# Transposing each user block and computing its router logits in one set of PE matmuls against a joined identity and gate matrix

A Trainium2 kernel in raw Bass, reviewed for correctness before it was run.

## The reference

~~~python
import numpy as np
import jax
import jax.numpy as jnp
def _softmax(x, axis=-1):
    return jax.nn.softmax(x, axis=axis)
def _gelu(x):
    return jax.nn.gelu(x, approximate=True)
def _silu(x):
    return jax.nn.silu(x)
def _sigmoid(x):
    return jax.nn.sigmoid(x)
def _layernorm(x, axis=-1, eps=1e-05):
    m = jnp.mean(x, axis=axis, keepdims=True)
    v = jnp.var(x, axis=axis, keepdims=True)
    return (x - m) / jnp.sqrt(v + eps)
def _scatter_add(tgt, idx, src, axis=0):
    return tgt.at[idx].add(src)
def _segment_sum(src, seg, n):
    return jax.ops.segment_sum(src, seg, n)
kernel_name = 'mk_adj_ffn_d1_adj_r2_4bbfc5'
def setup_inputs(seed: int=0):
    np.random.seed(seed)
    _w = jnp.asarray
    def _rec_inputs():
        import jax
        import jax.numpy as jnp
        _gk = jax.random.key(seed)
        x = -8.776e-05 + 1 * jax.random.normal(jax.random.fold_in(_gk, 1), (10000, 128), jnp.float32)
        _a = jax.random.bernoulli(jax.random.fold_in(_gk, 2), 0.0016, (10000, 10000))
        _a = jnp.logical_or(_a, jnp.eye(10000, dtype=bool))
        _af = _a.astype(jnp.float32)
        _af = _af * jax.random.uniform(jax.random.fold_in(_gk, 3), (10000, 10000), jnp.float32, 0.05, 1)
        adj = _af
        return (x, adj)
    x, adj = _rec_inputs()
    def _L0_gnn_setup():
        import jax, jax.numpy as jnp
        import numpy as np
        N_USER = 10000
        N_ITEM = 10000
        HID = 128
        key = jax.random.key(seed)
        k1, k2, k3, k4, k5, k6, k7 = jax.random.split(key, 7)
        scale = 1.0 / np.sqrt(HID)
        return {'user_feat': jax.random.normal(k1, (N_USER, HID), dtype=jnp.float32), 'item_feat': jax.random.normal(k2, (N_ITEM, HID), dtype=jnp.float32), 'adj': jax.random.uniform(k3, (N_USER, N_ITEM), dtype=jnp.float32), 'W_item': jax.random.uniform(k4, (HID, HID), dtype=jnp.float32, minval=-scale, maxval=scale), 'b_item': jax.random.uniform(k5, (HID,), dtype=jnp.float32, minval=-scale, maxval=scale), 'W_user': jax.random.uniform(k6, (HID, HID), dtype=jnp.float32, minval=-scale, maxval=scale), 'b_user': jax.random.uniform(k7, (HID,), dtype=jnp.float32, minval=-scale, maxval=scale)}
    _L0_gnn_all = _L0_gnn_setup()
    _L0_gnn_in = {k: v for k, v in _L0_gnn_all.items() if k in ('item_feat', 'W_item', 'b_item', 'W_user', 'b_user')}
    del _L0_gnn_all
    def _L0_ffn_setup():
        import math
        import jax, jax.numpy as jnp
        import numpy as np
        CAPACITY_FACTOR = 1.25
        key = jax.random.key(seed)
        ks = jax.random.split(key, 5)
        B, L, D, F, E = (8, 4096, 128, 512, 8)
        h = jax.random.normal(ks[0], (B, L, D), dtype=jnp.float32)
        gate_w = jax.random.normal(ks[1], (D, E), dtype=jnp.float32) * 0.02
        gate_b = jnp.zeros((E,), dtype=jnp.float32)
        w1 = jax.random.normal(ks[2], (E, D, F), dtype=jnp.float32) * (1.0 / math.sqrt(D))
        b1 = jnp.zeros((E, F), dtype=jnp.float32)
        w2 = jax.random.normal(ks[3], (E, F, D), dtype=jnp.float32) * (1.0 / math.sqrt(F))
        b2 = jnp.zeros((E, D), dtype=jnp.float32)
        return {'h': h, 'gate_w': gate_w, 'gate_b': gate_b, 'w1': w1, 'b1': b1, 'w2': w2, 'b2': b2}
    _L0_ffn_all = _L0_ffn_setup()
    _L0_ffn_in = {k: v for k, v in _L0_ffn_all.items() if k in ('gate_w', 'gate_b', 'w1', 'b1', 'w2', 'b2')}
    del _L0_ffn_all
    return {'x': x, 'adj': adj, 'L0_gnn_item_feat': _L0_gnn_in['item_feat'], 'L0_gnn_W_item': _L0_gnn_in['W_item'], 'L0_gnn_b_item': _L0_gnn_in['b_item'], 'L0_gnn_W_user': _L0_gnn_in['W_user'], 'L0_gnn_b_user': _L0_gnn_in['b_user'], 'L0_ffn_gate_w': _L0_ffn_in['gate_w'], 'L0_ffn_gate_b': _L0_ffn_in['gate_b'], 'L0_ffn_w1': _L0_ffn_in['w1'], 'L0_ffn_b1': _L0_ffn_in['b1'], 'L0_ffn_w2': _L0_ffn_in['w2'], 'L0_ffn_b2': _L0_ffn_in['b2']}
def reference(x, adj, L0_gnn_item_feat, L0_gnn_W_item, L0_gnn_b_item, L0_gnn_W_user, L0_gnn_b_user, L0_ffn_gate_w, L0_ffn_gate_b, L0_ffn_w1, L0_ffn_b1, L0_ffn_w2, L0_ffn_b2):
    import jax
    import jax.numpy as jnp
    def _L0_gnn_ref(user_feat, item_feat, adj, W_item, b_item, W_user, b_user):
        import jax, jax.numpy as jnp
        import numpy as np
        N_USER = 10000
        N_ITEM = 10000
        HID = 128
        h = item_feat @ W_item.T + b_item
        b = user_feat @ W_user.T + b_user
        return jax.nn.relu(adj @ h + b)
    def _L0_ffn_ref(h, gate_w, gate_b, w1, b1, w2, b2):
        import math
        import jax, jax.numpy as jnp
        import numpy as np
        CAPACITY_FACTOR = 1.25
        B, L, D = h.shape
        E = gate_w.shape[1]
        T = B * L
        C = max(1, math.ceil(CAPACITY_FACTOR * T / E))
        x = h.reshape(T, D)
        logits = x @ gate_w + gate_b
        probs = jax.nn.softmax(logits, axis=-1)
        idx = jnp.argmax(probs, axis=-1)
        prb = jnp.take_along_axis(probs, idx[:, None], axis=1)[:, 0]
        one_hot = jax.nn.one_hot(idx, E, dtype=jnp.float32)
        pos = (jnp.cumsum(one_hot, axis=0) * one_hot).sum(-1).astype(jnp.int32) - 1
        kept = pos < C
        pos_safe = jnp.where(kept, pos, C)
        buf = jnp.zeros((E, C, D), dtype=h.dtype).at[idx, pos_safe].set(x, mode='drop')
        hmid = jax.nn.relu(jnp.einsum('ecd,edf->ecf', buf, w1) + b1[:, None, :])
        ybuf = jnp.einsum('ecf,efd->ecd', hmid, w2) + b2[:, None, :]
        pos_g = jnp.minimum(pos, C - 1)
        y_tok = ybuf[idx, pos_g] * (prb * kept)[:, None]
        y = y_tok.reshape(B, L, D)
        y = jnp.nan_to_num(y, nan=0.0, posinf=10000.0, neginf=-10000.0)
        return y
    x = x + _L0_gnn_ref(_layernorm(x, axis=-1), L0_gnn_item_feat, adj, L0_gnn_W_item, L0_gnn_b_item, L0_gnn_W_user, L0_gnn_b_user)
    x = x + _L0_ffn_ref(_layernorm(x, axis=-1)[None], L0_ffn_gate_w, L0_ffn_gate_b, L0_ffn_w1, L0_ffn_b1, L0_ffn_w2, L0_ffn_b2)[0]
    return x
_drawn_inputs = setup_inputs
def setup_inputs(seed=0):
    import zlib
    import numpy as np
    out = dict(_drawn_inputs(seed))
    spreads = {'L0_ffn_gate_b': (0.0, 0.1), 'L0_ffn_b1': (0.0, 0.8), 'L0_ffn_b2': (0.0, 0.797)}
    factors = {}
    for name, (base, spread) in spreads.items():
        noise = np.random.default_rng([zlib.crc32(name.encode()), seed]).standard_normal(out[name].shape)
        drawn = base * np.exp(spread * noise) if base else spread * noise
        out[name] = jnp.asarray(drawn.astype(out[name].dtype))
    for name, factor in factors.items():
        out[name] = (out[name] * factor).astype(out[name].dtype)
    return out
~~~

## The kernel before

This version passed the check below.

Parts that the change does not touch are left out, as marked.

~~~python
from contextlib import ExitStack
import concourse.bass as bass
from concourse import mybir
ALU = mybir.AluOpType
ACT = mybir.ActivationFunctionType
AX = mybir.AxisListType
F32 = mybir.dt.float32
F32R = mybir.dt.float32r
U32 = mybir.dt.uint32
HID = 128
USERS = 10000
ITEMS = 10000
TILES = 4
TP = 125
BLOCK = TILES * TP
BLOCKS = USERS // BLOCK
FULL = ITEMS // 128
REM = ITEMS - FULL * 128
PACK = 3 * REM
CHUNKS = FULL + 1
SIZES = [4] * 19 + [3]
GROUPS = len(SIZES)
FIRST = [sum(SIZES[:g]) for g in range(GROUPS)]
GMAX = max(SIZES)
RAW = 10
HI_RING = 4
PER_RAW = GROUPS // RAW
PEEL = 4
COUNTED = BLOCKS - 3
EARLY = 2
assert sum(SIZES) == CHUNKS and GMAX <= 4 and BLOCKS * BLOCK == USERS
EXPERTS = 8
FF = 512
FC = FF // 128
CAP = -(-5 * USERS // (4 * EXPERTS))
SLOT_P = 98
UNIT = 4 * SLOT_P
UNITS_E = -(-CAP // UNIT)
SLOTS_E = UNITS_E * UNIT
SLOTS = EXPERTS * SLOTS_E
UNITS = EXPERTS * UNITS_E
RUN = 14
RUNS = SLOTS_E // RUN
EDGE = EXPERTS * RUN
assert SLOTS_E % RUN == 0 and max(RUNS, EDGE) <= TP
BODY = 2 * UNITS_E
LAG_IN, LAG_MID, LAG_Y, LAG_OUT = 1, 2, 3, 4
YRING = 4
REC = 132
C_GATE, C_RSTD, C_NB, C_TOK = 128, 129, 130, 131
NO_TOKEN = 16384
assert COUNTED * BLOCK > EXPERTS * EARLY * UNIT
BEYOND = 1.0e6
ALL_OF_17 = (BLOCKS // 2 - 1) * TILES * 16
ALL_LANDED = BLOCKS // 2 * TILES * 16
EPS = 1e-5
CLIP = 1.0e4
W2 = FC * HID + FC + 1
COLS = {}
_at = 0
for _name, _n in (("ident", 128), ("tri", TP), ("rev", TILES * EXPERTS), ("tok", 2 * TILES),
                  ("w_user", HID), ("gate_w", EXPERTS), ("gate_b", TILES * EXPERTS),
                  ("run_at", 1), ("run_no", EXPERTS), ("edge_of", EXPERTS),
                  ("starts", RUNS), ("edge_no", 1), ("edge_at", 1), ("b_user", 1),
                  ("expert_no", EXPERTS), ("unit_end", BODY)):
    COLS[_name] = (_at, _at + _n)
    _at += _n
NCONST = _at
def build(nc, adj_m, adj_r, items_t, x, x_t, consts, item_consts, w1, w2, rec_d, out):
    ctx = ExitStack()
    with ctx:
        def sb(name, shape, dt=F32):
            return ctx.enter_context(nc.sbuf_tensor(name, shape, dt))
        def sem(name):
            return ctx.enter_context(nc.semaphore(name))
        cst = sb("cst", [128, NCONST])
        def const(name, rows=128):
            a, b = COLS[name]
            return cst[0:rows, a:b]
        ident = const("ident")
        h_hi = sb("h_hi", [128, CHUNKS * HID], F32R)
        h_at = nc.sbuf_base
        h_lo = sb("h_lo", [128, CHUNKS * HID], F32R)
        h_raw = nc.alloc_sbuf_tensor_at("h_raw", [128, CHUNKS * HID], F32, offset=h_at)
        raw_at = nc.sbuf_base
        raw = sb("raw", [128, RAW, GMAX * BLOCK])
        a_lo = nc.alloc_sbuf_tensor_at("a_lo", [128, RAW, GMAX * BLOCK], F32R, offset=raw_at)
        a_hi = sb("a_hi", [128, HI_RING, GMAX * BLOCK], F32R)
        zeros = h_raw[:, 0:RUN * REC]
        xb = sb("xb", [TP, TILES, HID])
        xT = sb("xT", [128, BLOCK])
        rows = sb("rows", [TP, TILES, HID])
        colsT = sb("colsT", [128, BLOCK])
        gnn = sb("gnn", [128, BLOCK])
        w_item, b_item = gnn[:, 0:HID], gnn[:, HID:2 * HID]
        late = sb("late", [128, 2 * TILES * REC])
        rec = late[0:TP, :].rearrange("p (q j c) -> p q j c", q=2, j=TILES)
        items = late[:, 0:2 * GMAX * HID].rearrange("p (r n) -> p r n", r=2)
        ones = sb("ones", [TP, TP])
# ... lines 100 to 110 left out
        carrier_pool = sb("carrier_pool", [TP, 3])
        lg = sb("lg", [TP, TILES, EXPERTS])
        lgm = sb("lgm", [TP, TILES, EXPERTS])
        mx = sb("mx", [TP, TILES])
# ... lines 115 to 157 left out
        hm = tail(128, 2, FC, UNIT)
        def in_h_lo(at, n):
            return h_lo[:, at:at + 2 * n].rearrange("p (r n) -> p r n", r=2)
        SORT_AT = 16 * HID
        w1_hi, w1_lo = in_h_lo(SORT_AT, FF), in_h_lo(SORT_AT + 2 * FF, FF)
        x2q_hi, x2q_lo = in_h_lo(SORT_AT + 4 * FF, UNIT), in_h_lo(SORT_AT + 4 * FF + 2 * UNIT, UNIT)
        FFN_HIGH = (SORT_AT + 4 * FF + 4 * UNIT - 1) // (GMAX * HID) + 1
        assert FFN_HIGH <= GROUPS - HI_RING
        yT = tail(128, 2, UNIT)
        y, ypos, yneg, ymask = (tail(SLOT_P, 1, 4 * HID) for _ in range(4))
        yout = tail(SLOT_P, YRING, 4, HID)
        order = sb("order", [1, EXPERTS], U32)
        landed_at = sb("landed_at", [1, BODY], U32)
        bank = [ctx.enter_context(nc.psum_tensor(f"bank{i}", [128, 512], F32)) for i in range(8)]
        acc = bank[0:2]
        ps_gnn, ps_x, _, ps_h0, ps_h1 = bank[2:7]
        ps_logit, ps_logit_last = (t[0:TP, 2 * EXPERTS:(2 + TILES) * EXPERTS].rearrange("p (j e) -> p j e", j=TILES)
                                   for t in (bank[4], bank[7]))
        ps_count = bank[7][0:TP, 0:EXPERTS]
        ps_total = bank[7][0:TP, EXPERTS:2 * EXPERTS]
        ps_h = [ps_h0, ps_h1]
        ps_mid = [bank[0], bank[2], bank[3], bank[1]]
        ps_in, ps_y, ps_out = bank[4], bank[5], bank[6]
        consts_loaded = sem("consts_loaded")
        zeros_set = sem("zeros_set")
        total_done = sem("total_done")
        clear_runs_ready = sem("clear_runs_ready")
        clear_edge_ready = sem("clear_edge_ready")
        runs_cleared = sem("runs_cleared")
        edges_cleared = sem("edges_cleared")
        scattered = [sem(f"scattered{i}") for i in range(2)]
        passed_on = [sem(f"passed_on{i}") for i in range(2)]
        set_up = sem("set_up")
# ... lines 191 to 205 left out
        xl_ready = sem("xl_ready")
        xl_turned = sem("xl_turned")
        xlT_ready = sem("xlT_ready")
        users_done = sem("users_done")
        xT_loaded = sem("xT_loaded")
        gate_mean_set = sem("gate_mean_set")
        gate_mean_done = sem("gate_mean_done")
        gate_centred = sem("gate_centred")
        gnn_ready = sem("gnn_ready")
        x1T_ready = sem("x1T_ready")
        x1_turned = sem("x1_turned")
        x1_ready = sem("x1_ready")
        var_ready = sem("var_ready")
        rstd_ready = sem("rstd_ready")
        norm_ready = sem("norm_ready")
        logits_done = sem("logits_done")
        shifted = sem("shifted")
        exp_done = sem("exp_done")
        run_ready = sem("run_ready")
        count_done = sem("count_done")
        slots_ready = sem("slots_ready")
        dve_chain = sem("dve_chain")
        dve_unused_chain = sem("dve_unused_chain")
        x_chain_done = sem("x_chain_done")
        x1_chain_done = sem("x1_chain_done")
        weights_loaded = [sem(f"weights_loaded{i}") for i in range(2)]
        recq_loaded = [sem(f"recq_loaded{i}") for i in range(BODY)]
        x2q_ready = sem("x2q_ready")
        x2q_turned = sem("x2q_turned")
        x2q_hi_ready = sem("x2q_hi_ready")
        x2q_lo_ready = sem("x2q_lo_ready")
# ... lines 237 to 249 left out
        sent = [sem(f"sent{i}") for i in range(YRING)]
        class Chain:
            def __init__(self, eng, s, per):
                self.eng, self.s, self.per, self.n, self.base = eng, s, per, 0, 0
            def round(self, r):
                assert self.n in (0, self.per), (self.n, self.per)
                self.n, self.base = 0, r * self.per
            def did(self, ins):
                ins.then_inc(self.s, 1)
                self.n += 1
            def link(self, ins):
                self.did(ins)
                self.eng.wait_ge(self.s, self.base + self.n)
# ... lines 263 to 279 left out
        def has(at, lag, first=EARLY):
            return at is None or first <= at - lag < UNITS
        def is_last(b, of=1):
            return isinstance(b, int) and b >= BLOCKS - of
        def group_cols(g):
# ... lines 285 to 298 left out
        def _(sp):
# ... lines 300 to 324 left out
            def pack_h():
# ... lines 326 to 328 left out
                sp.dma_start(h_hi[2 * REM:PACK, cols].bitcast(F32), h_hi[0:REM, cols].bitcast(F32)).then_inc(h_packed, 16)
            sp.dma_start(cst[:, :], consts).then_inc(consts_loaded, 16)
            sp.dma_start(gnn[:, 0:2 * HID], item_consts).then_inc(consts_loaded, 16)
            load_items(0)
            load_items(1)
# ... lines 334 to 362 left out
            def store_last_x1():
                sp.wait_ge(x1_ready, BLOCKS)
                sp.dma_start(out[(BLOCKS - 1) * BLOCK:USERS, :].rearrange("(p j) d -> p j d", j=TILES),
                             rec[:, 1, :, 0:HID]).then_inc(stored, 16)
            sp.wait_ge(lo_used, (BLOCKS - 1) * GROUPS + RAW + weight_slots)
            load_weights(0)
# ... lines 369 to 383 left out
        def _(act):
# ... lines 385 to 393 left out
            def h_high(g):
                act.wait_ge(h_biased, g + 1)
                a, n = FIRST[g] * HID, SIZES[g] * HID
                m = n - HID if g == GROUPS - 1 else n
                last = nc.scalar.copy(h_hi[:, a:a + m], h_raw[:, a:a + m])
                if m < n:
                    last = nc.scalar.copy(h_hi[0:REM, a + m:a + n], h_raw[0:REM, a + m:a + n])
                last.then_inc(h_hi_ready, 1)
            def high(b, g):
                act.wait_ge(raw_loaded[g % RAW], loads(b, g))
                if not isinstance(b, int) or b > 0 or g >= HI_RING:
                    act.wait_ge(hi_used, b * GROUPS + g - HI_RING + 1)
                    act.wait_ge(lo_ready, b * GROUPS + g - HI_RING + 1)
                if g == HI_RING - 1 and (not isinstance(b, int) or b > 0):
                    act.wait_ge(lo_used, b * GROUPS)
                m, n = full_cols(g), group_cols(g)
                last = nc.scalar.copy(a_hi[:, g % HI_RING, 0:m], raw[:, g % RAW, 0:m])
                if m < n:
                    last = nc.scalar.copy(a_hi[0:PACK, g % HI_RING, m:n], raw[0:PACK, g % RAW, m:n])
                last.then_inc(hi_ready, 1)
            def take_gnn(n, q):
                act.wait_ge(lo_used, (n + 1) * GROUPS)
                if not isinstance(n, int) or n > 0:
                    act.wait_ge(logits_done, n)
                    act.wait_ge(x1_turned, n)
                nc.scalar.activation(gnn[:, 0:BLOCK], acc[q][:, 0:BLOCK], ACT.Relu,
                                     bias=const("b_user")).then_inc(gnn_ready, 1)
            def take_x1(n, q, pairs):
                act.wait_ge(x1_turned, n + 1)
                if not isinstance(n, int) or n > 1:
                    act.wait_ge(scattered[q], pairs * (TILES * 16))
                    act.wait_ge(passed_on[q], pairs * (TILES * 16))
                turned = ps_out if is_last(n) else ps_gnn
                nc.scalar.copy(rec[:, q, :, 0:HID],
                               turned[0:TP, :].rearrange("p (j d) -> p j d", j=TILES)).then_inc(x1_ready, 1)
            def normalize_x(b):
                act.wait_ge(x_norm, b + 1)
                if not isinstance(b, int) or b > 0:
                    act.wait_ge(xl_turned, b)
                for j in range(TILES):
                    last = nc.scalar.activation(rows[:, j, :], xb[:, j, :], ACT.Identity,
                                                scale=xrs[:, j:j + 1], bias=xnb[:, j:j + 1])
                last.then_inc(xl_ready, 1)
            def take_xl(b):
                act.wait_ge(xl_turned, b + 1)
                if not isinstance(b, int) or b > 0:
                    act.wait_ge(users_done, b)
                nc.scalar.copy(colsT[:, :], ps_x[:, 0:BLOCK]).then_inc(xlT_ready, 1)
            def exps(m):
                act.wait_ge(shifted, m + 1)
                nc.scalar.activation(ex[:, :, :], lgm[:, :, :], ACT.Exp).then_inc(exp_done, 1)
            def body(i, q):
                b = i * 2 + q
                fixed = isinstance(b, int)
                for g in range(GROUPS):
                    high(b, g)
# ... lines 450 to 455 left out
                    if g == 7 and (not fixed or b > 1):
                        exps(b - 2)
                    if g == 8 and not is_last(b):
                        act.wait_ge(xl_ready, b + 1)
                        load_x(i + q, 1 - q)
# ... lines 461 to 478 left out
            def split_w1(i, k):
                e = i * 2 + k // UNITS_E
                act.wait_ge(weights_loaded[k // UNITS_E], (i + 1) * 32)
                if not isinstance(i, int):
                    act.wait_ge(mid_done, (e - 1) * (UNITS_E * FC))
                nc.scalar.copy(w1_hi[:, k // UNITS_E, :], wb1[:, k // UNITS_E, :]).then_inc(w1_hi_ready, 1)
            def normalize_slots(i, k):
                n = i * BODY + k
# ... lines 487 to 494 left out
            def slots_high(i, k):
                n = i * BODY + k
                act.wait_ge(x2q_turned, n + 1)
                if not isinstance(i, int) or n >= 2:
                    act.wait_ge(mid_done, (n - 1) * FC)
                nc.scalar.copy(x2q_hi[:, k % 2, :], ps_in[:, 0:UNIT]).then_inc(x2q_hi_ready, 1)
            def take_mid(i, k):
                n = i * BODY + k
# ... lines 503 to 508 left out
            def take_y(i, k):
                n = i * BODY + k
                act.wait_ge(y_done, n + 1)
                if not isinstance(i, int) or n >= 2:
                    act.wait_ge(y_turned, n - 1)
                nc.scalar.activation(yT[:, k % 2, :], ps_y[:, 0:UNIT], ACT.Identity,
# ... lines 515 to 528 left out
            def step(i, k, at):
                if has(at, 0) and k % UNITS_E == 0:
                    split_w1(i, k)
                if has(at, LAG_IN):
                    slots_high(i, k - LAG_IN)
                if has(at, 0, EARLY + 1):
                    normalize_slots(i, k)
                if has(at, LAG_MID):
                    take_mid(i, k - LAG_MID)
                if has(at, LAG_Y):
                    take_y(i, k - LAG_Y)
            steps(act, step)
        @block.vector
        def _(dve):
            v = nc.vector
            chain = Chain(dve, dve_chain, 22)
            x_chain = Chain(dve, x_chain_done, 2)
            x1_chain = Chain(dve, x1_chain_done, 2)
            unused_chain = Chain(dve, dve_unused_chain, 9)
            rev = const("rev", TP).rearrange("p (j e) -> p j e", j=TILES)
            gate_b = const("gate_b", TP).rearrange("p (j e) -> p j e", j=TILES)
            def each(t):
                return t[:, :].unsqueeze(2).broadcast_to([TP, TILES, EXPERTS])
            def h_bias(g):
                dve.wait_ge(h_product, g + 1)
                n, a = SIZES[g], FIRST[g] * HID
                m = n - 1 if g == GROUPS - 1 else n
                last = v.tensor_tensor(h_raw[:, a:a + m * HID].rearrange("p (c d) -> p c d", d=HID),
                                       ps_h[g % 2][:, 0:m * HID].rearrange("p (c d) -> p c d", d=HID),
                                       b_item.unsqueeze(1).broadcast_to([128, m, HID]), ALU.add)
                if m < n:
                    last = v.tensor_tensor(h_raw[0:REM, a + m * HID:a + n * HID], ps_h[g % 2][0:REM, m * HID:n * HID],
                                           b_item[0:REM, :], ALU.add)
                last.then_inc(h_biased, 1)
            def h_low(g):
                dve.wait_ge(h_hi_ready, g + 1)
                a, n = FIRST[g] * HID, SIZES[g] * HID
                m = n - HID if g == GROUPS - 1 else n
                last = v.tensor_tensor(h_lo[:, a:a + m], h_raw[:, a:a + m], h_hi[:, a:a + m].bitcast(F32), ALU.subtract)
                if m < n:
# ... lines 569 to 580 left out
            def variance(rows_of, stats, means, out_var, own_chain, done):
# ... lines 582 to 585 left out
                for j in range(TILES):
                    last = v.bn_aggr(means[:, j, :], stats[:, j, :])
                own_chain.link(last)
                v.tensor_scalar(out_var[:, :].unsqueeze(2), means[:, :, 1:2], EPS, None,
                                ALU.add).then_inc(done, 1)
# ... lines 591 to 595 left out
            def x_offset(b):
                dve.wait_ge(x_rstd, b + 1)
                if not isinstance(b, int) or b > 0:
                    dve.wait_ge(xl_ready, b)
                v.scalar_tensor_tensor(out=xnb[:, :].unsqueeze(2), in0=xmv[:, :, 0:1], scalar=-1.0,
                                       in1=xrs[:, :].unsqueeze(2), op0=ALU.mult,
                                       op1=ALU.mult).then_inc(x_norm, 1)
            def add_x(n):
                dve.wait_ge(gnn_ready, n + 1)
                dve.wait_ge(xT_loaded, (n + 1) * 16)
                v.tensor_tensor(gnn[:, :], gnn[:, :], xT[:, :], ALU.add).then_inc(x1T_ready, 1)
            def x1_variance(n, q):
                x1_chain.round(n)
                dve.wait_ge(x1_ready, n + 1)
                variance(rec[:, q, :, :], st, mv, ve, x1_chain, var_ready)
            def x1_offset(n, q):
                dve.wait_ge(rstd_ready, n + 1)
                v.scalar_tensor_tensor(out=rec[:, q, :, C_NB:C_NB + 1], in0=mv[:, :, 0:1], scalar=-1.0,
                                       in1=rec[:, q, :, C_RSTD:C_RSTD + 1], op0=ALU.mult,
                                       op1=ALU.mult).then_inc(norm_ready, 1)
            def choose(n, q):
                chain.round(n)
                dve.wait_ge(logits_done, n + 1)
                dve.wait_ge(rstd_ready, n + 1)
                raw_logit = ps_logit_last if is_last(n) else ps_logit
                chain.link(v.tensor_tensor(lg[:, :, :], raw_logit, rec[:, q, :, C_RSTD:C_RSTD + 1].broadcast_to(
                    [TP, TILES, EXPERTS]), ALU.mult))
                chain.link(v.tensor_tensor(lg[:, :, :], lg[:, :, :], gate_b, ALU.add))
                chain.did(v.tensor_scalar(tok[:, :, :], tok[:, :, :], float(BLOCK), None, ALU.add))
                chain.link(v.tensor_reduce(mx[:, :], lg[:, :, :], AX.X, ALU.max))
                v.tensor_tensor(lgm[:, :, :], lg[:, :, :], each(mx), ALU.subtract).then_inc(shifted, 1)
            def pick(n):
                dve.wait_ge(shifted, n + 1)
                chain.link(v.scalar_tensor_tensor(out=wmask[:, :, :], in0=lgm[:, :, :], scalar=0.0, in1=rev,
                                                  op0=ALU.is_ge, op1=ALU.mult))
                chain.link(v.tensor_reduce(best[:, :], wmask[:, :, :], AX.X, ALU.max))
                chain.link(v.tensor_tensor(oh[:, :, :], rev, each(best), ALU.is_equal))
                chain.did(v.tensor_copy(run[:, 0, :], oh[:, 0, :]))
                chain.link(v.tensor_tensor(run[:, 1, :], oh[:, 0, :], oh[:, 1, :], ALU.add))
                chain.link(v.tensor_tensor(run[:, 2, :], run[:, 1, :], oh[:, 2, :], ALU.add))
                v.tensor_tensor(run[:, 3, :], run[:, 2, :], oh[:, 3, :], ALU.add).then_inc(run_ready, 1)
            def find_unused():
                dve.wait_ge(total_done, 1)
                unused_chain.round(0)
                unused_chain.link(v.tensor_scalar(cut[:, :], ps_total, float(CAP), None, ALU.min))
                unused_chain.did(v.tensor_scalar(used[:, :], cut[0:RUNS, :], const("run_at", RUNS), BEYOND,
                                                 ALU.is_gt, ALU.mult))
                unused_chain.link(v.tensor_tensor(cut_of[:, :], cut[0:EDGE, :], const("edge_of", EDGE), ALU.mult))
                unused_chain.link(v.tensor_reduce(edge[:, :], cut_of[:, :], AX.X, ALU.add))
                v.tensor_tensor(clear_runs[:, :], used[:, :], const("run_no", RUNS),
                                ALU.add).then_inc(clear_runs_ready, 1)
            def find_edges():
                dve.wait_ge(hi_used, (BLOCKS - 1) * GROUPS + 4)
                unused_chain.link(v.tensor_scalar(begun[:, :], const("starts", EDGE), edge[:, :], None, ALU.is_lt))
                unused_chain.link(v.tensor_reduce(runs_begun[:, :], begun[:, :], AX.X, ALU.add))
                unused_chain.did(v.tensor_scalar(edge_no[:, :], runs_begun[:, :], float(RUN), const("edge_no", EDGE),
                                                 ALU.mult, ALU.add))
                unused_chain.link(v.tensor_scalar(edge_slot[:, :], runs_begun[:, :], float(RUN),
                                                  const("edge_at", EDGE), ALU.mult, ALU.add))
                unused_chain.link(v.tensor_tensor(taken[:, :], edge[:, :], edge_no[:, :], ALU.is_gt))
                v.scalar_tensor_tensor(out=clear_edge[:, :], in0=taken[:, :], scalar=BEYOND,
                                       in1=edge_slot[:, :], op0=ALU.mult, op1=ALU.add).then_inc(clear_edge_ready, 1)
            def find_order():
                order_chain = Chain(dve, dve_order_chain, 10)
# ... lines 660 to 687 left out
                v.tensor_scalar(landed_at[:, :], late_unit.rearrange("p a b -> p (a b)"), float(TILES * 16),
                                float(ALL_OF_17), ALU.mult, ALU.add).then_inc(order_ready, 1)
            def assign(n, q):
                dve.wait_ge(count_done, n + 1)
# ... lines 692 to 696 left out
            def settle(n, q):
# ... lines 698 to 711 left out
                v.scalar_tensor_tensor(out=slot[:, q, :], in0=drop[:, :], scalar=BEYOND,
                                       in1=slotf[:, :], op0=ALU.mult, op1=ALU.add).then_inc(slots_ready, 1)
            def body(i, q):
                b = i * 2 + q
# ... lines 716 to 764 left out
            dve.wait_ge(consts_loaded, 32)
            v.tensor_copy(tok[:, :, :].rearrange("p a j -> p (a j)"), const("tok", TP)).then_inc(set_up, 1)
            v.memset(colsT[:, 0:HID], 1.0 / HID).then_inc(gate_mean_set, 1)
            dve.wait_ge(gate_mean_done, 1)
            v.tensor_tensor(const("gate_w"), const("gate_w"), ps_x[:, 0:EXPERTS], ALU.subtract).then_inc(gate_centred, 1)
            dve.wait_ge(set_up, 4)
            h_bias(0)
# ... lines 772 to 784 left out
            def gate_and_add(i, k):
# ... lines 786 to 791 left out
                v.tensor_tensor(yf.rearrange("p (j d) -> p j d", j=4),
                                ps_out[0:SLOT_P, :].rearrange("p (j d) -> p j d", j=4),
                                recq[:, r, :, C_GATE:C_GATE + 1].broadcast_to([SLOT_P, 4, HID]),
                                ALU.mult).then_inc(y_gated, 1)
                dve.wait_ge(y_gated, n + 1)
                v.tensor_scalar(ypos[:, 0, :], yf, 0.0, CLIP, ALU.max, ALU.min)
# ... lines 798 to 901 left out
        def _(pe):
# ... lines 903 to 912 left out
            def high_part(b, q, g):
# ... lines 914 to 920 left out
                for c in range(min(SIZES[g], FULL - FIRST[g])):
                    k = FIRST[g] + c
                    a = a_hi[:, g % HI_RING, c * BLOCK:(c + 1) * BLOCK]
                    nc.tensor.matmul(acc[q][:, 0:BLOCK], h_hi[:, k * HID:(k + 1) * HID], a,
                                     start=(k == 0), stop=False)
                    last = nc.tensor.matmul(acc[q][:, 0:BLOCK], h_lo[:, k * HID:(k + 1) * HID], a,
                                            start=False, stop=False)
                last.then_inc(hi_used, 1)
            def low_part(b, q, g):
                pe.wait_ge(lo_ready, b * GROUPS + g + 1)
                for c in range(min(SIZES[g], FULL - FIRST[g])):
                    k = FIRST[g] + c
                    last = nc.tensor.matmul(acc[q][:, 0:BLOCK], h_hi[:, k * HID:(k + 1) * HID],
                                            a_lo[:, g % RAW, c * BLOCK:(c + 1) * BLOCK],
                                            start=False, stop=False)
                if g == GROUPS - 1:
                    if isinstance(b, int) and b == 0:
                        pe.wait_ge(h_packed, 32)
                    c = FULL - FIRST[g]
                    last = nc.tensor.matmul(acc[q][:, 0:BLOCK], h_hi[0:PACK, FULL * HID:CHUNKS * HID],
                                            a_hi[0:PACK, g % HI_RING, c * BLOCK:(c + 1) * BLOCK],
                                            start=False, stop=True)
                last.then_inc(lo_used, 1)
            def turn_x(b):
                pe.wait_ge(xl_ready, b + 1)
                if not isinstance(b, int) or b > 0:
                    pe.wait_ge(xlT_ready, b)
                for j in range(TILES):
                    last = nc.tensor.transpose(ps_x[:, j * TP:(j + 1) * TP], rows[:, j, :], ident[0:TP, 0:TP])
                last.then_inc(xl_turned, 1)
            def users(b, q):
                pe.wait_ge(xlT_ready, b + 1)
                nc.tensor.matmul(acc[q][:, 0:BLOCK], const("w_user"), colsT[:, :], start=False,
                                 stop=False).then_inc(users_done, 1)
            def logits(n):
                pe.wait_ge(x1T_ready, n + 1)
                if not isinstance(n, int) or n > 0:
                    pe.wait_ge(shifted, n)
                to = ps_logit_last if is_last(n) else ps_logit
                for j in range(TILES):
                    last = nc.tensor.matmul(to[:, j, :], gnn[:, j * TP:(j + 1) * TP], const("gate_w"),
                                            start=True, stop=True)
                last.then_inc(logits_done, 1)
            def turn_x1(n):
                if not isinstance(n, int) or n > 0:
                    pe.wait_ge(x1_ready, n)
                turned = ps_out if is_last(n) else ps_gnn
                for j in range(TILES):
                    last = nc.tensor.transpose(turned[0:TP, j * HID:(j + 1) * HID], gnn[:, j * TP:(j + 1) * TP],
                                               ident)
                last.then_inc(x1_turned, 1)
            def count(m):
                pe.wait_ge(run_ready, m + 1)
                nc.tensor.matmul(ps_count, const("tri", TP), run[:, 3, :], start=True, stop=False)
                nc.tensor.matmul(ps_count, ones[:, :], counts[:, :], start=False, stop=True).then_inc(count_done, 1)
            def total(m):
                pe.wait_ge(run_ready, m + 1)
                nc.tensor.matmul(ps_total, ones[:, :], run[:, 3, :], start=True, stop=False)
                nc.tensor.matmul(ps_total, ones[:, :], counts[:, :], start=False, stop=True).then_inc(total_done, 1)
            def body(i, q):
                b = i * 2 + q
                fixed = isinstance(b, int)
                for g in range(GROUPS):
                    if fixed and b == 0 and g + 2 < GROUPS:
                        h_chunks(g + 2)
                    high_part(b, q, g)
                    if g > 0:
                        low_part(b, q, g - 1)
                    elif not fixed or b > 0:
                        low_part(b - 1, 1 - q, GROUPS - 1)
                    if g == 4 and (not fixed or b > 1):
                        if fixed and b == BLOCKS - 2:
                            total(b - 2)
                        count(b - 2)
                    if g == (2 if is_last(b) else 5) and (not fixed or b > 0):
                        logits(b - 1)
                        turn_x1(b - 1)
                    if g == 8:
                        turn_x(b)
                    if g == 14:
                        users(b, q)
                    if is_last(b):
                        if g == 9:
                            count(b - 1)
                        if g >= GROUPS - EARLY:
                            turn_slots(0, g - GROUPS + EARLY)
            def turn_slots(i, k):
                n = i * BODY + k
                pe.wait_ge(x2q_ready, n + 1)
                if not isinstance(i, int) or n > 0:
                    pe.wait_ge(x2q_lo_ready, n)
                for j in range(4):
                    last = nc.tensor.transpose(ps_in[:, j * SLOT_P:(j + 1) * SLOT_P], x2q[:, k % 2, j, :],
                                               ident[0:SLOT_P, 0:SLOT_P])
                last.then_inc(x2q_turned, 1)
            def mid(i, k, chunks=range(FC)):
# ... lines 1017 to 1019 left out
                for f in chunks:
                    if not isinstance(i, int) or n > 0:
                        pe.wait_ge(hm_ready, (n - 1) * FC + f + 1)
                    cols = slice(f * 128, (f + 1) * 128)
                    to = ps_mid[f][:, 0:UNIT]
                    nc.tensor.matmul(to, w1_hi[:, w, cols], x2q_hi[:, k % 2, :], start=True, stop=False)
                    nc.tensor.matmul(to, w1_lo[:, w, cols], x2q_hi[:, k % 2, :], start=False, stop=False)
                    nc.tensor.matmul(to, w1_hi[:, w, cols], x2q_lo[:, k % 2, :], start=False,
                                     stop=True).then_inc(mid_done, 1)
            def second(i, k, chunks=range(FC)):
                n, w = i * BODY + k, k // UNITS_E % 2
                pe.wait_ge(hm_ready, (n + 1) * FC)
                if not isinstance(i, int) or n > 0:
                    pe.wait_ge(yT_ready, n)
                for f in chunks:
                    last = nc.tensor.matmul(ps_y[:, 0:UNIT], wb2[:, w, f * HID:(f + 1) * HID], hm[:, k % 2, f, :],
                                            start=(f == 0), stop=(f == FC - 1))
                    if f == FC - 1:
                        last.then_inc(y_done, 1)
            def turn_y(i, k):
                n = i * BODY + k
                pe.wait_ge(yT_ready, n + 1)
                if not isinstance(i, int) or n > 0:
                    pe.wait_ge(y_gated, n)
                for j in range(4):
                    last = nc.tensor.transpose(ps_out[0:SLOT_P, j * HID:(j + 1) * HID],
                                               yT[:, k % 2, j * SLOT_P:(j + 1) * SLOT_P], ident)
                last.then_inc(y_turned, 1)
            pe.wait_ge(consts_loaded, 32)
            pe.wait_ge(set_up, 4)
            pe.wait_ge(gate_mean_set, 1)
            nc.tensor.matmul(ps_x[:, 0:EXPERTS], colsT[:, 0:HID], const("gate_w"), start=True,
                             stop=True).then_inc(gate_mean_done, 1)
            pe.wait_ge(gate_centred, 1)
            h_chunks(0)
            h_chunks(1)
            blocks(pe, body)
            low_part(BLOCKS - 1, 1, GROUPS - 1)
            mid(0, 0, range(0, 3))
            pe.wait_ge(gnn_ready, BLOCKS)
            mid(0, 0, range(3, FC))
            logits(BLOCKS - 1)
            turn_x1(BLOCKS - 1)
            mid(0, 1)
            second(0, 0)
            second(0, 1, range(0, 2))
            count(BLOCKS - 1)
            turn_slots(0, 2)
            second(0, 1, range(2, FC))
            def step(i, k, at):
                if has(at, LAG_IN, EARLY + 1):
                    turn_slots(i, k - LAG_IN)
                if has(at, LAG_MID):
                    mid(i, k - LAG_MID)
                if has(at, LAG_OUT, 0):
                    turn_y(i, k - LAG_OUT)
                if has(at, LAG_Y):
                    second(i, k - LAG_Y)
            steps(pe, step)
def kernel(x, adj, L0_gnn_item_feat, L0_gnn_W_item, L0_gnn_b_item, L0_gnn_W_user, L0_gnn_b_user,
# ... lines 1080 to 1087 left out
    adj_r = np.tile(adj_t[:, FULL * 128:].reshape(BLOCKS, REM, BLOCK), (1, 3, 1))
    consts = np.zeros((128, NCONST), np.float32)
    def put(name, a):
        lo, hi = COLS[name]
        consts[:a.shape[0], lo:hi] = a
    q = np.arange(TP)
    put("ident", np.eye(128, dtype=np.float32))
    put("tri", (q[:, None] < q[None, :]).astype(np.float32))
    put("rev", np.tile((EXPERTS - np.arange(EXPERTS)).astype(np.float32), (TP, TILES)))
# ... lines 1097 to 1100 left out
    put("gate_b", np.tile(np.asarray(L0_ffn_gate_b), (TP, TILES)))
# ... lines 1102 to 1106 left out
    put("starts", np.tile((np.arange(RUNS) * RUN).astype(np.float32), (EDGE, 1)))
# ... lines 1108 to 1111 left out
    put("unit_end", np.tile(unit_end, BODY // UNITS_E)[None, :].astype(np.float32))
    put("b_user", np.asarray(L0_gnn_b_user).reshape(HID, 1))
    arrays = {
# ... lines 1115 to 1121 left out
        "item_consts": np.concatenate([np.asarray(L0_gnn_W_item).T, np.tile(np.asarray(L0_gnn_b_item), (128, 1))],
# ... lines 1123 to 1130 left out
    aps = [nc.dram_tensor(name, a.shape, mybir.dt.from_np(a.dtype), kind="ExternalInput").ap()
           for name, a in arrays.items()]
    rec_d = nc.dram_tensor("records", (SLOTS, REC), F32, kind="Internal").ap()
    out = nc.dram_tensor("out", (USERS, HID), F32, kind="ExternalOutput").ap()
# ... lines 1135 to 1138 left out
~~~

## The change

The change replaces the separate `logits` and `turn_x1` steps with one pass per block. `ident` and `gate_w` become neighbours in the constants, so `turn_w` is one [128, 136] moving operand, and each of the four matmuls gives a transposed tile and its eight raw logits together. Two tiles share a PSUM bank: banks 2 and 4 for ordinary blocks, banks 6 and 7 for the last. ScalarE copies the 128 transposed columns into `rec`, VectorE scales the logit columns by the row's rstd, and the `logits_done` semaphore goes away.

~~~diff
--- before.py
+++ after.py
@@ -57,10 +57,10 @@
 CLIP = 1.0e4
 W2 = FC * HID + FC + 1
 COLS = {}
 _at = 0
-for _name, _n in (("ident", 128), ("tri", TP), ("rev", TILES * EXPERTS), ("tok", 2 * TILES),
-                  ("w_user", HID), ("gate_w", EXPERTS), ("gate_b", TILES * EXPERTS),
+for _name, _n in (("ident", HID), ("gate_w", EXPERTS), ("tri", TP), ("rev", TILES * EXPERTS), ("tok", 2 * TILES),
+                  ("w_user", HID), ("gate_b", TILES * EXPERTS),
                   ("run_at", 1), ("run_no", EXPERTS), ("edge_of", EXPERTS),
                   ("starts", RUNS), ("edge_no", 1), ("edge_at", 1), ("b_user", 1),
                   ("expert_no", EXPERTS), ("unit_end", BODY)):
     COLS[_name] = (_at, _at + _n)
@@ -77,8 +77,9 @@
         def const(name, rows=128):
             a, b = COLS[name]
             return cst[0:rows, a:b]
         ident = const("ident")
+        turn_w = cst[:, COLS["ident"][0]:COLS["gate_w"][1]]
         h_hi = sb("h_hi", [128, CHUNKS * HID], F32R)
         h_at = nc.sbuf_base
         h_lo = sb("h_lo", [128, CHUNKS * HID], F32R)
         h_raw = nc.alloc_sbuf_tensor_at("h_raw", [128, CHUNKS * HID], F32, offset=h_at)
@@ -169,11 +170,13 @@
         order = sb("order", [1, EXPERTS], U32)
         landed_at = sb("landed_at", [1, BODY], U32)
         bank = [ctx.enter_context(nc.psum_tensor(f"bank{i}", [128, 512], F32)) for i in range(8)]
         acc = bank[0:2]
-        ps_gnn, ps_x, _, ps_h0, ps_h1 = bank[2:7]
-        ps_logit, ps_logit_last = (t[0:TP, 2 * EXPERTS:(2 + TILES) * EXPERTS].rearrange("p (j e) -> p j e", j=TILES)
-                                   for t in (bank[4], bank[7]))
+        _, ps_x, _, ps_h0, ps_h1 = bank[2:7]
+        TURN = HID + EXPERTS
+        ps_turn, ps_turn_last = ([t[0:TP, a:a + 2 * TURN].rearrange("p (j c) -> p j c", j=2) for t, a in pair]
+                                 for pair in (((bank[2], 0), (bank[4], 0)),
+                                              ((bank[6], 0), (bank[7], 2 * EXPERTS))))
         ps_count = bank[7][0:TP, 0:EXPERTS]
         ps_total = bank[7][0:TP, EXPERTS:2 * EXPERTS]
         ps_h = [ps_h0, ps_h1]
         ps_mid = [bank[0], bank[2], bank[3], bank[1]]
@@ -217,9 +220,8 @@
         x1_ready = sem("x1_ready")
         var_ready = sem("var_ready")
         rstd_ready = sem("rstd_ready")
         norm_ready = sem("norm_ready")
-        logits_done = sem("logits_done")
         shifted = sem("shifted")
         exp_done = sem("exp_done")
         run_ready = sem("run_ready")
         count_done = sem("count_done")
@@ -413,20 +415,19 @@
                 last.then_inc(hi_ready, 1)
             def take_gnn(n, q):
                 act.wait_ge(lo_used, (n + 1) * GROUPS)
                 if not isinstance(n, int) or n > 0:
-                    act.wait_ge(logits_done, n)
                     act.wait_ge(x1_turned, n)
                 nc.scalar.activation(gnn[:, 0:BLOCK], acc[q][:, 0:BLOCK], ACT.Relu,
                                      bias=const("b_user")).then_inc(gnn_ready, 1)
             def take_x1(n, q, pairs):
                 act.wait_ge(x1_turned, n + 1)
                 if not isinstance(n, int) or n > 1:
                     act.wait_ge(scattered[q], pairs * (TILES * 16))
                     act.wait_ge(passed_on[q], pairs * (TILES * 16))
-                turned = ps_out if is_last(n) else ps_gnn
-                nc.scalar.copy(rec[:, q, :, 0:HID],
-                               turned[0:TP, :].rearrange("p (j d) -> p j d", j=TILES)).then_inc(x1_ready, 1)
+                for half, turned in enumerate(ps_turn_last if is_last(n) else ps_turn):
+                    last = nc.scalar.copy(rec[:, q, 2 * half:2 * half + 2, 0:HID], turned[:, :, 0:HID])
+                last.then_inc(x1_ready, 1)
             def normalize_x(b):
                 act.wait_ge(x_norm, b + 1)
                 if not isinstance(b, int) or b > 0:
                     act.wait_ge(xl_turned, b)
@@ -540,9 +541,9 @@
             steps(act, step)
         @block.vector
         def _(dve):
             v = nc.vector
-            chain = Chain(dve, dve_chain, 22)
+            chain = Chain(dve, dve_chain, 23)
             x_chain = Chain(dve, x_chain_done, 2)
             x1_chain = Chain(dve, x1_chain_done, 2)
             unused_chain = Chain(dve, dve_unused_chain, 9)
             rev = const("rev", TP).rearrange("p (j e) -> p j e", j=TILES)
@@ -614,13 +615,15 @@
                                        in1=rec[:, q, :, C_RSTD:C_RSTD + 1], op0=ALU.mult,
                                        op1=ALU.mult).then_inc(norm_ready, 1)
             def choose(n, q):
                 chain.round(n)
-                dve.wait_ge(logits_done, n + 1)
+                dve.wait_ge(x1_ready, n + 1)
                 dve.wait_ge(rstd_ready, n + 1)
-                raw_logit = ps_logit_last if is_last(n) else ps_logit
-                chain.link(v.tensor_tensor(lg[:, :, :], raw_logit, rec[:, q, :, C_RSTD:C_RSTD + 1].broadcast_to(
-                    [TP, TILES, EXPERTS]), ALU.mult))
+                for half, turned in enumerate(ps_turn_last if is_last(n) else ps_turn):
+                    pair = slice(2 * half, 2 * half + 2)
+                    chain.did(v.tensor_tensor(lg[:, pair, :], turned[:, :, HID:TURN],
+                                              rec[:, q, pair, C_RSTD:C_RSTD + 1].broadcast_to([TP, 2, EXPERTS]),
+                                              ALU.mult))
                 chain.link(v.tensor_tensor(lg[:, :, :], lg[:, :, :], gate_b, ALU.add))
                 chain.did(v.tensor_scalar(tok[:, :, :], tok[:, :, :], float(BLOCK), None, ALU.add))
                 chain.link(v.tensor_reduce(mx[:, :], lg[:, :, :], AX.X, ALU.max))
                 v.tensor_tensor(lgm[:, :, :], lg[:, :, :], each(mx), ALU.subtract).then_inc(shifted, 1)
@@ -951,24 +954,17 @@
             def users(b, q):
                 pe.wait_ge(xlT_ready, b + 1)
                 nc.tensor.matmul(acc[q][:, 0:BLOCK], const("w_user"), colsT[:, :], start=False,
                                  stop=False).then_inc(users_done, 1)
-            def logits(n):
+            def turn_x1(n):
                 pe.wait_ge(x1T_ready, n + 1)
                 if not isinstance(n, int) or n > 0:
+                    pe.wait_ge(x1_ready, n)
                     pe.wait_ge(shifted, n)
-                to = ps_logit_last if is_last(n) else ps_logit
+                turned = ps_turn_last if is_last(n) else ps_turn
                 for j in range(TILES):
-                    last = nc.tensor.matmul(to[:, j, :], gnn[:, j * TP:(j + 1) * TP], const("gate_w"),
+                    last = nc.tensor.matmul(turned[j // 2][:, j % 2, :], gnn[:, j * TP:(j + 1) * TP], turn_w[:, :],
                                             start=True, stop=True)
-                last.then_inc(logits_done, 1)
-            def turn_x1(n):
-                if not isinstance(n, int) or n > 0:
-                    pe.wait_ge(x1_ready, n)
-                turned = ps_out if is_last(n) else ps_gnn
-                for j in range(TILES):
-                    last = nc.tensor.transpose(turned[0:TP, j * HID:(j + 1) * HID], gnn[:, j * TP:(j + 1) * TP],
-                                               ident)
                 last.then_inc(x1_turned, 1)
             def count(m):
                 pe.wait_ge(run_ready, m + 1)
                 nc.tensor.matmul(ps_count, const("tri", TP), run[:, 3, :], start=True, stop=False)
@@ -992,9 +988,8 @@
                         if fixed and b == BLOCKS - 2:
                             total(b - 2)
                         count(b - 2)
                     if g == (2 if is_last(b) else 5) and (not fixed or b > 0):
-                        logits(b - 1)
                         turn_x1(b - 1)
                     if g == 8:
                         turn_x(b)
                     if g == 14:
@@ -1057,9 +1052,8 @@
             low_part(BLOCKS - 1, 1, GROUPS - 1)
             mid(0, 0, range(0, 3))
             pe.wait_ge(gnn_ready, BLOCKS)
             mid(0, 0, range(3, FC))
-            logits(BLOCKS - 1)
             turn_x1(BLOCKS - 1)
             mid(0, 1)
             second(0, 0)
             second(0, 1, range(0, 2))
~~~

## The check

The check is the build for the chip, then a run in the instruction-level simulator with its race detector on. The run must end, and the outputs must be finite and agree with the reference within bounds. The ways it can end:

A. it passes
B. a data race: two accesses to the same memory (SBUF, PSUM or DRAM) that nothing orders, a PSUM bank conflict among them
C. a semaphore race: a wait that different increments can meet, or an increment or clear that is not ordered with a wait and can change what the wait sees
D. deadlock or hang: instructions wait on each other for ever, whether the build finds the cycle, the simulator stops, or the run times out
E. NaN or inf turns up in an output or on the way
F. wrong values: finite, but they differ from the reference by more than the check allows
G. a read of memory that was never written or still holds another tile's data, or an access out of bounds
H. the build refuses the kernel: no space, an operand or instruction that the hardware rules do not allow, or a check of the builder such as low-precision accumulation
I. the chip stops the program with an error

## The review, before the run

**`lg` inside `choose` (least trusted).** `Chain.did` only attaches an increment. `Chain.link` attaches one and then waits, so the wait comes after the linked instruction and never before it.

The old code made the rstd product a `link`, so VectorE waited for it before `chain.link(v.tensor_tensor(lg[:, :, :], lg[:, :, :], gate_b, ALU.add))`. The new loop issues both half products with `chain.did(v.tensor_tensor(lg[:, pair, :], ...))`. The gate_b add follows with no wait between.

In numbers, with base = 23n:
- The products raise `dve_chain` to base+1 and base+2.
- The add is issued at once. It reads both halves of `lg` and writes them in place.
- The first wait is for base+3, after the add.

The last waits before the add are `x1_ready` and `rstd_ready`, and both precede the products. This is therefore an unordered read after write, and a write after write, on `lg` in every block.

Sharing an engine does not close it. The Trainium skill's VectorE page says the drain between VectorE operations does not make a same-engine read after write safe without a semaphore. The second product lies directly in front of the add, so not even an intervening operation covers that half.

The visible code treats such pairs as needing a wait everywhere else. `pick` waits on its own engine's `shifted`, `gate_and_add` on `y_gated`, and `variance` links `bn_aggr`. The other `did` uses (`tok`, `run[:, 0, :]`, `used`, `edge_no`) have a link before their result is consumed.

**Chain count.** `choose` made 4 chain increments and now makes 5, which matches 22 → 23. The assertion in `round` holds, and a wait for base+3 needs all three increments. No semaphore ambiguity was found.

**Banks 2 and 4, reuse by the next block.** `turn_x1(n)` waits for `x1_ready` ≥ n (ScalarE finished copying block n-1) and `shifted` ≥ n (VectorE finished with its logits). Safe.

**ScalarE and VectorE in one bank.** `choose` waits for `x1_ready, n + 1`, so the copy out of the bank ends before VectorE reads the logit columns. No collision.

**Bank 2 becoming `ps_mid[1]`.** VectorE now reads bank 2 as well. PE's `count(b - 1)` at g == 9 of the last block waits for `run_ready`, which follows that read. `mid(0, 0)` comes later. Safe.

**Bank 4 becoming `ps_in`.** The old logits already used this bank. The same `count` precedes `turn_slots` at g ≥ 18. Safe.

**Bank 7 on the last block.** Columns 16 to 287 do not overlap `ps_count` (0:8) or `ps_total` (8:16). `turn_x1(BLOCKS - 1)` keeps the `x1T_ready` and `shifted` waits that `logits` had. `count(BLOCKS - 1)` follows `run_ready`, hence both readers. Bank 6 still takes transposed tiles of the last block, now two of them with their logits.

**Accumulation bits.** Each matmul is a complete group with `start=True, stop=True`. A later start clears bits and leaves the neighbouring tile's data intact.

**`gnn` reuse.** `take_gnn` waits for `x1_turned, n`, whose increment is now on the last joined matmul. That covers both the transpose and the logits.

**Deadlock.** The joined step waits on what the two old steps waited on. `rstd_ready` already implied `x1_ready`, so no new cycle appears.

**Shapes and constants.** Two tiles take 272 fp32 columns, under 512. `ident` at 0:128 and `gate_w` at 128:136 are contiguous, and PE waits for `gate_centred` first. The [125, 2, 128] copies and [125, 2, 8] products agree.

**Numerics.** Multiplying by the identity adds only zeros to each value, and the logits use the same operands as before. Nothing here suggests drift.

A: 0.08
B: 0.85
C: 0.01
D: 0.01
E: 0.01
F: 0.02
G: 0.01
H: 0.01
I: 0.00

Forecast: B

## The result

The version failed with a data race.

~~~text
RaceCondition: Single-core race (core 0)
READ(lg) without proper synchronization with prior op WRITE(lg) which is DVE instruction #140, but this READ is only synchronized with DVE instructions through #133.
Prior Instruction I-2952 : DVE TensorTensor wait:S[rstd_ready]>=1 out=[dt.float32@lg_set:[[32, 125], [1, 16]]] in=[dt.float32@bank2_set+128:[[512, 125], [136, 2], [1, 8]], dt.float32@late_set+129:[[1056, 125], [132, 2], [0, 8]]] op=AluOpType.mult  update:S[dve_chain]++1
Current Instruction I-2954 : DVE TensorTensor out=[dt.float32@lg_set:[[32, 125], [1, 32]]] in=[dt.float32@lg_set:[[32, 125], [1, 32]], dt.float32@cst_set+429:[[609, 125], [1, 32]]] op=AluOpType.add  update:S[dve_chain]++1
~~~

## The repair

A later version passed the same check. Against the failing version:

~~~diff
--- before.py
+++ after.py
@@ -614,21 +614,21 @@
                 v.scalar_tensor_tensor(out=rec[:, q, :, C_NB:C_NB + 1], in0=mv[:, :, 0:1], scalar=-1.0,
                                        in1=rec[:, q, :, C_RSTD:C_RSTD + 1], op0=ALU.mult,
                                        op1=ALU.mult).then_inc(norm_ready, 1)
             def choose(n, q):
                 chain.round(n)
                 dve.wait_ge(x1_ready, n + 1)
                 dve.wait_ge(rstd_ready, n + 1)
                 for half, turned in enumerate(ps_turn_last if is_last(n) else ps_turn):
                     pair = slice(2 * half, 2 * half + 2)
-                    chain.did(v.tensor_tensor(lg[:, pair, :], turned[:, :, HID:TURN],
-                                              rec[:, q, pair, C_RSTD:C_RSTD + 1].broadcast_to([TP, 2, EXPERTS]),
-                                              ALU.mult))
+                    chain.link(v.tensor_tensor(lg[:, pair, :], turned[:, :, HID:TURN],
+                                               rec[:, q, pair, C_RSTD:C_RSTD + 1].broadcast_to([TP, 2, EXPERTS]),
+                                               ALU.mult))
                 chain.link(v.tensor_tensor(lg[:, :, :], lg[:, :, :], gate_b, ALU.add))
                 chain.did(v.tensor_scalar(tok[:, :, :], tok[:, :, :], float(BLOCK), None, ALU.add))
                 chain.link(v.tensor_reduce(mx[:, :], lg[:, :, :], AX.X, ALU.max))
                 v.tensor_tensor(lgm[:, :, :], lg[:, :, :], each(mx), ALU.subtract).then_inc(shifted, 1)
             def pick(n):
                 dve.wait_ge(shifted, n + 1)
                 chain.link(v.scalar_tensor_tensor(out=wmask[:, :, :], in0=lgm[:, :, :], scalar=0.0, in1=rev,
                                                   op0=ALU.is_ge, op1=ALU.mult))
                 chain.link(v.tensor_reduce(best[:, :], wmask[:, :, :], AX.X, ALU.max))
~~~

## Why

**Fault.** The change splits the rstd product in `choose` into two instructions and issues both with `chain.did(v.tensor_tensor(lg[:, pair, :], turned[:, :, HID:TURN], ...))`. `did` attaches an increment and counts it, and does not wait. The next instruction, `chain.link(v.tensor_tensor(lg[:, :, :], lg[:, :, :], gate_b, ALU.add))`, reads both halves of `lg` and writes them in place. Its `link` waits only after the add has been issued, so it cannot protect the add's own operands. In the old code the single product was a `link`, and that wait stood between product and add.

**Order of events.** In the round for block n the base is 23n:
- VectorE passes `x1_ready` and `rstd_ready`.
- The first product will raise `dve_chain` to base+1, and the second to base+2.
- The add is issued at once.
- The first chain wait is for base+3, behind the add.

**How the message fits.**
- I-2952 carries `wait:S[rstd_ready]>=1`, so n + 1 = 1 and this is block 0.
- It reads `bank2_set+128`, the first half's logit columns at HID = 128. It writes 16 columns of `lg` with no offset. This is the half 0 product.
- I-2954 reads 32 columns of `lg` and `cst_set+429`. With the new order of `COLS`, `gate_b` starts at 128 + 8 + 125 + 32 + 8 + 128 = 429. This is the gate bias add, and its line shows no wait.
- The checker says the read is synchronized only through DVE instruction #133, while the write is #140. No wait between the two proves that the write is complete.

The message names one pair. By the code, the half 1 product is unordered with the add in the same way, and the add's in-place write is unordered with both product writes. The message reports neither.

**Repair.** The only changed statement turns `chain.did` into `chain.link` for both products. VectorE now waits for base+1 after the first and base+2 after the second, so both products are complete before the add is issued. This cures the fault, because the wait is on the products' own completion increments. `did` and `link` each count one, so the round stays at 23 and `Chain(dve, dve_chain, 23)` needs no change.

The wait for base+2 alone would order the add behind both products, since that value cannot be reached without both increments. The products touch disjoint halves of `lg`, so the wait after the first serves no dependency between them. A version with `link` only on the second product is the smaller repair; not run.

**Not involved.** The reordered `COLS`, `turn_w`, the PSUM split over banks 2, 4, 6 and 7, the two-part `take_x1`, the joined `turn_x1` and the removal of `logits_done` are all unchanged in the version that passed.

**Not settled.** No outputs of the failing version are shown, so no run tells whether its values would have been wrong. Whether the half 1 pair would have been reported next is also not run.

## On a chip

It may do harm: the Trainium skill's page "VectorE: DVE Perf Modes" reports stale reads on trn2 between consecutive VectorE operations without a semaphore, which here would feed old `lg` values into routing. Its measured cases were cleared by one intervening VectorE operation, so half 1, written directly before the add, is more exposed than the reported half 0. This exact shape, a small in-place fp32 add, is not among the measured cases, and no chip run is shown.

## The review in hindsight

The forecast and the cause were both right. The deciding step was reading the two `Chain` methods for where the wait falls: "the wait comes after the linked instruction and never before it". With that, the switch from one `link` to two `did` calls leaves the add with no wait but those ahead of the products. The message shows the same thing, a wait on `rstd_ready` at the product and none at the add.

The review also did not let the shared engine or the correct count of 23 stand in for ordering. It expected the race in every block, and the report came at block 0. It stressed half 1 as the half with no intervening operation, while the checker reported half 0. It had named both halves, so this is no flaw.

## What to carry to other kernels

When one instruction is split into several, carry its wait over to the last piece, and check that the consumer stands behind a wait that counts every piece. An increment total that still matches proves only the bookkeeping, and a wait attached after the consumer does not protect what the consumer reads. Two operations on the same VectorE still need a wait or an explicit drain for a read after write: the race detector demands it, and stale reads without a semaphore have been measured on trn2.
